# A change to a kernel

A Trainium2 kernel in raw Bass. Each change is traced through the code before it is run; then its result is given, and at the end why.

## The inputs

From the reference program:

~~~python
kernel_name = 'mk_cond_seq_d4_seqx_r4_11be6b'
~~~

The reference program's inputs, by name, type and shape:

~~~text
x: float32 [16, 256, 288]
cond_1152: float32 [16, 288]
L0_cond_P: float32 [288, 64]
L0_cond_W: float32 [2016, 288]
L0_cond_b: float32 [2016]
L1_cond_W_qkv: float32 [288, 864]
L1_cond_b_qkv: float32 [864]
L1_cond_W_proj: float32 [288, 288]
L1_cond_b_proj: float32 [288]
L1_cond_W_fc1: float32 [288, 1152]
L1_cond_b_fc1: float32 [1152]
L1_cond_W_fc2: float32 [1152, 288]
L1_cond_b_fc2: float32 [288]
L1_cond_W_ada: float32 [288, 1728]
L1_cond_b_ada: float32 [1728]
L2_cond_qkv_w: float32 [288, 864]
L2_cond_qkv_b: float32 [864]
L2_cond_out_w: float32 [288, 288]
L2_cond_out_b: float32 [288]
L2_cond_w1: float32 [288, 1152]
L2_cond_b1: float32 [1152]
L2_cond_w2: float32 [1152, 288]
L2_cond_b2: float32 [288]
L2_cond_ada_w: float32 [288, 1728]
L2_cond_ada_b: float32 [1728]
L3_cond_w_qkv: float32 [288, 864]
L3_cond_b_qkv: float32 [864]
L3_cond_w_proj: float32 [288, 288]
L3_cond_b_proj: float32 [288]
L3_cond_w_fc1: float32 [288, 1152]
L3_cond_b_fc1: float32 [1152]
L3_cond_w_fc2: float32 [1152, 288]
L3_cond_b_fc2: float32 [288]
L3_cond_w_ada: float32 [288, 1728]
L3_cond_b_ada: float32 [1728]
~~~

## The kernel

This version passes the check below. Parts that the changes do not touch are left out, as marked.

~~~python
from contextlib import ExitStack
import concourse.bass as bass
from concourse import mybir
F32 = mybir.dt.float32
F32R = mybir.dt.float32r
ALU = mybir.AluOpType
ACT = mybir.ActivationFunctionType
AX = mybir.AxisListType
P = 128
B, T, C = 16, 256, 288
R = 64
L = 3
H = 16
HD = C // H
KC, NCH = 96, 3
FF = 4 * C
NPAIR = B // 2
SQUARINGS = 8
EPS = 1e-6
MOD_KINDS = (0, 3, 1, 4)
STACK = KC + 2
STACK_LOW = slice(R, KC + 1)
MOD_WIDTH = 2 * P + KC
GATE_START = 4 * MOD_WIDTH
ADA = GATE_START + 2 * C
NG = H // 4
NF = FF // P
QK_ROWS, QK_TILES = 7 * HD, 5
PAIR = 2 * HD
V_START = QK_ROWS * QK_TILES
IN_COLS = V_START + C
QK_USES, UP_USES = 3, 5
PAIR_ROWS, SHIFTED_ROWS = 6 * HD, 6 * HD + 2
SCALE = float(HD) ** -0.5
TILES = 4
TILE_COLS = 2 * MOD_WIDTH
SKEW_COLS = 256
WIDE = 8
PHASES = R // WIDE + 1
ROWS = WIDE + 1
def rotation_setup(nc, dram, keep):
    return
def apply_rotation(nc, dram, keep):
    return
def prepare(nc, dram, keep, early):
    mods, ident = keep["mods"], keep["ident"]
    with ExitStack() as ctx:
        def sb(name, shape, dt=F32):
            return ctx.enter_context(nc.sbuf_tensor(name, shape, dt))
        def sem(name):
            return ctx.enter_context(nc.semaphore(f"{name}_early"))
        def psum(name, shape):
            return ctx.enter_context(nc.psum_tensor(name, shape, F32))
        GATE_PART = 2 * C // TILES
        ROW_COLS = MOD_WIDTH + GATE_PART
        XF = 2 * C
        BOTH = R + WIDE
        TOP, GRAM, ALL = slice(0, R), slice(R, P), slice(0, P)
        TOP_COLS, GRAM_COLS = slice(WIDE, BOTH), slice(0, R)
        cond = sb("cond", [KC, NCH, B])
        silu_c = sb("silu_c", [KC + 1, NCH, B])
        w_ada = sb("w_ada", [KC + 1, 2, NCH, ADA])
        g_rot = sb("rotations", [P, NPAIR, C])
        ef_all = sb("skew_ef", [P, NPAIR * 2 * R])
        v_rot = ef_all[:, :].rearrange("p (q c) -> p q c", c=SKEW_COLS)
        ef = ef_all[:, :].rearrange("p (n m c) -> p n m c", n=NPAIR, m=2)
        a_raw = sb("a_rows", [P, NPAIR, R])
        skew_mask = sb("skew_mask", [P, R])
        a_pos = sb("a_pos", [P, NPAIR, R])
        a_neg = sb("a_neg", [P, NPAIR, R])
        powers = sb("powers", [P, NPAIR, 2, R])
        odd = sb("odd", [P, NPAIR, R])
        even = sb("even", [P, NPAIR, R])
        mod_rows = sb("mod_rows", [P, L, ROW_COLS])
        one = sb("one", [P, 1])
        p_t = sb("p_t", [R, C])
        p_nat = sb("p_nat", [KC, NCH, R])
        unit = sb("unit", [P, BOTH])
        low = sb("low", [P, BOTH])
        mask = sb("mask", [P, BOTH, ROWS])
        eye = sb("eye", [P, WIDE * WIDE])
        block_ones = sb("block_ones", [P, P])
        both = sb("both", [P, 2 * R])
# ... lines 84 to 90 stand in the diff
        spread = sb("spread", [P, WIDE, WIDE])
# ... lines 92 to 98 stand in the diff
        inv_norm = sb("inv_norm", [R, 2, R])
        diag = sb("diag", [R, R])
        inv_beta = sb("inv_beta", [R, 1])
        c_low = sb("c_low", [R, R])
        c_mat = sb("c_mat", [R, R])
        c_t = sb("c_t", [R, 2, R])
        c_twice = sb("c_twice", [P, R])
        u_t = sb("u_t", [P, C])
        x_t = sb("x_t", [KC, 2, NCH, T])
        shared = sb("w_rot_x", [P, R * R * NCH])
        w_rot = [shared[0:KC + 1, n * 1024 * NCH:(n + 1) * 1024 * NCH].rearrange("k (c e) -> k c e", c=NCH) for n in range(4)]
        x_all = shared[:, 0:B * XF].rearrange("p (s t c) -> p s t c", s=B, t=2)
        z_all = shared[:, B * XF:B * XF + NPAIR * T].rearrange("p (n t) -> p n t", t=T)
        f_c = shared[:, B * XF + NPAIR * T:B * XF + NPAIR * (T + R)].rearrange("p (n c) -> p n c", c=R)
        chain_a = psum("chain_a", [P, 512])
        chain_b = psum("chain_b", [P, 512])
        ps_a = psum("ps_a", [P, 512])
        ps_b = psum("ps_b", [P, 512])
        ada_ps = psum("ada_ps", [P, 2, 512])
        xt_ps = psum("xt_ps", [P, 2, 512])
        s_cond = sem("s_cond")
        s_ident = sem("s_ident")
        s_unit = sem("s_unit")
        s_low = sem("s_low")
        s_skew_mask = sem("s_skew_mask")
        s_p = sem("s_p")
        s_p_t = sem("s_p_t")
        s_basis = sem("s_basis")
        s_wada = [sem(f"s_wada{l}") for l in range(L)]
        s_wrot = [sem(f"s_wrot{n}") for n in range(4)]
        s_x = [sem(f"s_x{n}") for n in range(3)]
        s_init = sem("s_init")
        s_fixed = sem("s_fixed")
        s_eye = sem("s_eye")
        s_table = sem("s_table")
        s_ready = sem("s_ready")
        s_twin = sem("s_twin")
        s_silu = sem("s_silu")
        s_skew_ps = sem("s_skew_ps")
        s_v = sem("s_v")
        s_v_st = [sem("s_v_st_sp"), sem("s_v_st_pool")]
        s_a_ld = [sem("s_a_ld_sp"), sem("s_a_ld_pool")]
        s_a_pos = sem("s_a_pos")
        s_a_neg = sem("s_a_neg")
        s_product = sem("s_product")
        s_power = sem("s_power")
        s_odd = sem("s_odd")
        s_even = sem("s_even")
        s_exp = sem("s_exp")
        s_square_ps = sem("s_square_ps")
        s_rows_ps = sem("s_rows_ps")
        s_rows = sem("s_rows")
        s_mods_ps = sem("s_mods_ps")
        s_mods = sem("s_mods")
        s_gates_st = sem("s_gates_st")
        s_xt_ps = sem("s_xt_ps")
        s_xt = sem("s_xt")
        s_z_ps = sem("s_z_ps")
        s_z = sem("s_z")
# ... lines 158 to 165 stand in the diff
        s_whole = sem("s_whole")
        s_whole_a = sem("s_whole_a")
        s_whole_b = sem("s_whole_b")
        s_whole_t = sem("s_whole_t")
        s_spread = sem("s_spread")
        s_eight = sem("s_eight")
        s_both_ps = sem("s_both_ps")
        s_tile = sem("s_tile")
        s_own = sem("s_own")
        s_both = sem("s_both")
        s_reset = sem("s_reset")
        s_norm = sem("s_norm")
        s_norm_col = sem("s_norm_col")
        s_diag = sem("s_diag")
        s_c_low = sem("s_c_low")
        s_c_mat = sem("s_c_mat")
        s_c_ps = sem("s_c_ps")
        s_c_t = sem("s_c_t")
        s_c_twice = sem("s_c_twice")
        s_u_ps = sem("s_u_ps")
        s_u = sem("s_u")
        s_fc_ps = sem("s_fc_ps")
        s_fc = sem("s_fc")
        s_g_ps = sem("s_g_ps")
        s_g = sem("s_g")
        s_d_ps = sem("s_d_ps")
        s_out = sem("s_out")
        block = ctx.enter_context(nc.Block())
        LAST = PHASES - 1
        FILLS = 4 * SQUARINGS
        GROUPS = ((0, 4), (4, 10), (10, B))
        SQUARES = {5: range(0, 8), 6: range(8, 17), 7: range(17, 26), 8: range(26, FILLS)}
        PAIRS = {2: (0,), 3: (1,), 4: (2, 3), 5: (4,), 6: (5,), 7: (6,), 8: (7,)}
        POWERS_AT = 3
        def x_group(s):
            return [n for n, (a, b) in enumerate(GROUPS) if a <= s < b][0]
        def pairs_of(f):
            return slice(2 * (f % 4), 2 * (f % 4) + 2)
        def halves_of(k):
            return GRAM if k == 0 else TOP if k == LAST else ALL
        def in_block(k):
            return slice(WIDE * k, WIDE * k + WIDE)
        a_view = dram["v_scratch"].rearrange("(n two) (i j) -> two i n j", two=2, i=R)
        def skew_store(engine, q, half):
            engine.wait_ge(s_v, q + 1)
            for i in (2 * half, 2 * half + 1):
                n = TILES * q + i
                engine.dma_start(dram["v_scratch"][:, n * SKEW_COLS:(n + 1) * SKEW_COLS],
                                 v_rot[32 * i:32 * i + B, q, :]).then_inc(s_v_st[half], 16)
        def skew_load(engine, q, half):
            for stored in s_v_st:
                engine.wait_ge(stored, 32 * (q + 1))
            rows = slice(R // 4 * q, R // 4 * (q + 1))
            engine.dma_start(a_raw[half * R + rows.start:half * R + rows.stop, :, :], a_view[half, rows]).then_inc(s_a_ld[half], 16)
        @block.sync
        def _(sp):
            sp.dma_start(p_nat[:, :, :], dram["p_nat"]).then_inc(s_p, 16)
            sp.dma_start(cond[:, :, :], dram["cond_t"]).then_inc(s_cond, 16)
            for n in range(4):
                part = slice(n * 1024, (n + 1) * 1024)
                sp.dma_start(w_rot[n][0:KC, :, :], dram["w_rot"][0:KC, :, part]).then_inc(s_wrot[n], 16)
                sp.dma_start(w_rot[n][KC:KC + 1, NCH - 1, :], dram["w_rot"][KC:KC + 1, NCH - 1, part]).then_inc(s_wrot[n], 16)
                if n == 0:
                    sp.dma_start(ident[:, :], dram["ident"]).then_inc(s_ident, 16)
                    sp.dma_start(both[TOP, TOP_COLS], dram["p_t"][:, 0:R]).then_inc(s_p_t, 16)
                    sp.dma_start(both[GRAM, R:2 * R], dram["ident"][0:R, 0:R]).then_inc(s_p_t, 16)
            sp.dma_start(skew_mask[:, :], dram["skew_mask"]).then_inc(s_skew_mask, 16)
            sp.dma_start(p_t[:, :], dram["p_t"]).then_inc(s_basis, 16)
            for q in range(4):
                skew_store(sp, q, 0)
# ... lines 236 to 259 left out
        def _(pool):
# ... lines 261 to 267 left out
            for n, h in enumerate((TOP, GRAM)):
# ... lines 269 to 279 left out
            G.tensor_scalar(rstd[:, 0, :], mean_var[:, :, 1], EPS, None, ALU.add).then_inc(early["s_pow"], 1)
# ... lines 281 to 283 left out
        def _(act):
            A = nc.scalar.activation
            for h, cols in ((GRAM, GRAM_COLS), (TOP, TOP_COLS)):
                act.dma_start(unit[h, cols], dram["ident"][0:R, 0:R]).then_inc(s_unit, 16)
                act.dma_start(low[h, cols], dram["lower"][:, 1, :]).then_inc(s_low, 16)
            act.wait_ge(s_low, 32)
            act.wait_ge(s_fixed, 1)
            act.wait_ge(s_init, 2)
            A(mask[:, :, WIDE], low[:, :], ACT.Copy).then_inc(s_ready, 1)
            act.wait_ge(s_eye, 2)
            act.wait_ge(s_unit, 32)
            def identity_part(k):
                A(tiles[:, k % 2, 0:WIDE, WIDE:2 * WIDE], eye[:, :].rearrange("p (r c) -> p r c", c=WIDE), ACT.Copy).then_inc(s_reset, 1)
                A(tiles[:, k % 2, WIDE, WIDE:2 * WIDE], unit[:, in_block(k)], ACT.Copy).then_inc(s_reset, 1)
            identity_part(0)
            identity_part(1)
            for n in range(2):
                A(whole[:, n, :], unit[:, :], ACT.Copy).then_inc(s_ready, 1)
            act.wait_ge(s_cond, 16)
            A(silu_c[0:KC, :, :], cond[:, :, :], ACT.Silu).then_inc(s_silu, 1)
            act.wait_ge(s_silu, 1)
            A(gram_norm[TOP, 0:1], unit[TOP, 0:1], ACT.Sqrt).then_inc(s_table, 1)
            for half in range(2):
                A(twin[:, half, :], unit[TOP, TOP_COLS], ACT.Copy).then_inc(s_twin, 1)
            def constant_stacks():
                k_stack, v_sb = early["k_stack"], early["v_sb"]
                act.wait_ge(s_init, 3)
                A(v_sb[:, :, :, :].rearrange("p k h d -> p (k h d)"), one[:, 0:1].to_broadcast([P, 2 * H * 32]), ACT.Copy)\
                    .then_inc(early["s_init"], 1)
                for u in (0, 4):
                    A(k_stack[:, u:u + 4, :, :].rearrange("p u n t -> p (u n t)"),
                      one[:, 0:1].to_broadcast([P, 8 * T]), ACT.Copy, scale=0.0).then_inc(early["s_kinit"], 1)
            def constant_rows():
                act.wait_ge(early["s_kinit"], 2)
                act.wait_ge(s_ident, 16)
                k_stack, rows = early["k_stack"], slice(P - 32, P)
                for par in range(2):
                    for u in (0, 4):
                        A(k_stack[rows, u:u + 4, par, :], one[rows, 0:1].unsqueeze(2).to_broadcast([32, 4, T]), ACT.Copy,
                          scale=ident[rows, PAIR_ROWS + par:PAIR_ROWS + par + 1]).then_inc(early["s_kinit"], 1)
            def high_weights(n):
                act.wait_ge(early["s_stage"][n], 16)
                for high, _, full in early["conversion"](n, slice(0, early["pieces"][n]["rows"])):
                    last = A(high, full, ACT.Copy)
                last.then_inc(early["s_v_high"], 2)
            def skew_out(q):
                act.wait_ge(s_skew_ps, q + 1)
                at = q // 2 * SKEW_COLS
                A(v_rot[:, q, :], ada_ps[:, q % 2, at:at + SKEW_COLS], ACT.Copy).then_inc(s_v, 1)
            def transposed_out(s):
                act.wait_ge(s_xt_ps, s + 1)
                if s >= 2:
                    act.wait_ge(s_z_ps, s // 2)
                A(x_t[:, s % 2, 0:2, :], xt_ps[0:KC, 0, :].rearrange("p (c t) -> p c t", t=T), ACT.Copy).then_inc(s_xt, 1)
                A(x_t[:, s % 2, 2, :], xt_ps[0:KC, 1, 0:T], ACT.Copy).then_inc(s_xt, 1)
            def in_space_out(n):
                act.wait_ge(s_z_ps, n + 1)
                A(z_all[:, n, :], xt_ps[:, 1, T:2 * T], ACT.Copy).then_inc(s_z, 1)
            def pair_out(n):
                transposed_out(2 * n)
                transposed_out(2 * n + 1)
                in_space_out(n)
            def powers_out(n):
                act.wait_ge(s_product, n + 1)
                A(powers[:, :, n, :], (ps_a, ps_b)[n][:, :].rearrange("p (n c) -> p n c", c=R), ACT.Copy).then_inc(s_power, 1)
            def mod_rows_out(l):
                act.wait_ge(s_rows_ps, l + 1)
                A(mod_rows[:, l, 0:MOD_WIDTH], ada_ps[:, 0, 0:MOD_WIDTH], ACT.Copy).then_inc(s_rows, 1)
                A(mod_rows[:, l, MOD_WIDTH:ROW_COLS], ada_ps[:, 1, 0:GATE_PART], ACT.Copy).then_inc(s_rows, 1)
            def mods_out(l):
                act.wait_ge(s_mods_ps, l + 1)
                out = ada_ps[:, 0, 0:NCH * P].rearrange("p (c k b) -> p k c b", c=NCH, b=32)
                here = slice(l * B, (l + 1) * B)
                for rows, c in ((slice(0, P), slice(0, 2)), (slice(0, KC), slice(2, 3))):
                    for k in range(4):
# ... lines 359 to 369 stand in the diff
            def both_out(k):
                act.wait_ge(s_own, k + 2)
                if k + 1 == LAST:
                    A(c_low[:, :], chain_b[GRAM, P + R:2 * P], ACT.Copy).then_inc(s_c_low, 1)
                    return
                A(both[TOP, TOP_COLS], chain_b[TOP, P + WIDE:P + BOTH], ACT.Copy).then_inc(s_both, 1)
                A(both[GRAM, :], chain_b[GRAM, P:2 * P], ACT.Copy).then_inc(s_both, 1)
            def reset(k):
                if k + 2 <= LAST:
                    A(whole[:, k % 2, in_block(k)], unit[:, in_block(k)], ACT.Copy).then_inc(s_ready, 1)
                    identity_part(k + 2)
            for k in range(PHASES):
                if k == 0:
                    constant_stacks()
                    skew_out(0)
                if k == 1:
                    constant_rows()
                    skew_out(1)
                    skew_out(2)
                    a, b = GROUPS[0]
                    act.dma_start(x_all[:, a:b, :, :], dram["x"][a:b].rearrange("s p t c -> p s t c")).then_inc(s_x[0], 16)
                if k == 2:
                    skew_out(3)
                if k == POWERS_AT:
                    powers_out(0)
                    powers_out(1)
                for n in PAIRS.get(k, ()):
                    pair_out(n)
                if k == 2:
                    act.wait_ge(s_a_pos, 1)
                    A(a_neg[:, :, :], a_pos[:, :, :], ACT.Copy, scale=-1.0).then_inc(s_a_neg, 1)
                if k in (6, 7, 8):
                    high_weights(k - 6)
                if k == LAST:
                    mod_rows_out(0)
                    mods_out(0)
                if k < LAST:
                    norms(k)
                    whole_t_out(k)
                    both_out(k)
                    reset(k)
            mod_rows_out(1)
            act.wait_ge(s_u_ps, 1)
            A(u_t[:, :], ps_b[:, 0:C], ACT.Copy).then_inc(s_u, 1)
            mods_out(1)
            for n in range(NPAIR):
                act.wait_ge(s_g_ps, n + 1)
                A(g_rot[:, n, :], xt_ps[:, n % 2, 0:C], ACT.Copy).then_inc(s_g, 1)
                if n == 4:
                    mod_rows_out(2)
                if n == 5:
                    mods_out(2)
        @block.tensor
        def _(pe):
            mm = nc.tensor.matmul
            pe.wait_ge(s_p, 16)
            for c in range(NCH):
                last = mm(ps_a[GRAM, GRAM_COLS], p_nat[:, c, :], p_nat[:, c, :], start=c == 0, stop=c == NCH - 1,
                          tile_position=(0, R))
            last.then_inc(s_gram_ps, 1)
            def halves(out, lhs, rhs):
                for h in (TOP, GRAM):
                    last = mm(out[h], lhs[h], rhs[h], start=True, stop=True, tile_position=(h.start, h.start))
                return last
            def transposed_whole(k, bank):
                for h, cols in ((TOP, TOP_COLS), (GRAM, GRAM_COLS)):
                    last = mm(bank[h, cols], whole[h, k % 2, cols], ident[h, h], start=True, stop=True,
                              tile_position=(h.start, h.start))
                return last
            def next_rows(k):
                pe.wait_ge(s_spread, k + 1)
                h = halves_of(k)
                mm(chain_a[h, P:P + R], block_ones[h, h], spread[h, :, :].rearrange("p r c -> p (r c)"), start=True, stop=True,
                   tile_position=(h.start, h.start)).then_inc(s_eight, 1)
            def change_phase(k):
# ... lines 445 to 451 left out
                mm(chain_b[TOP, P + WIDE:P + BOTH], whole_t[TOP, TOP_COLS], both[TOP, TOP_COLS], start=True, stop=True,
                   tile_position=(0, 0))
                mm(chain_b[GRAM, P:2 * P], whole_t[GRAM, GRAM_COLS], both[GRAM, :], start=True, stop=True,
# ... lines 455 to 535 left out
            for k in range(PHASES):
# ... lines 537 to 549 left out
                    product(ps_b, powers[:, :, 0, :], powers[:, :, 0, :])
                    high_powers()
                    transposed(2 * n + 1)
                    in_space(n)
                if k == POWERS_AT + 1:
                    pe.wait_ge(s_odd, 3)
                    product(ada_ps[:, 0, :], a_neg, odd)
                if k not in SQUARES and k != POWERS_AT:
                    for n in PAIRS.get(k, ()):
                        pair_in_space(n)
                for i, f in enumerate(SQUARES.get(k, ())):
                    square(f)
                    for n in PAIRS[k]:
                        if i == 1:
                            transposed(2 * n)
                        if i == 3:
                            transposed(2 * n + 1)
                        if i == 5:
                            in_space(n)
                if k == LAST:
                    modulation_rows(0)
                    modulation_columns(0)
                if k < LAST:
                    change_phase(k)
            pe.wait_ge(s_twin, 2)
            pe.wait_ge(s_c_mat, 1)
            mm(chain_a[TOP, 256:256 + P], c_mat[:, :], twin[:, :, :], start=True, stop=True).then_inc(s_c_ps, 1)
            mm(chain_b[:, 256:256 + R], twin[:, :, :], c_mat[:, :], start=True, stop=True).then_inc(s_c_ps, 1)
            modulation_rows(1)
            pe.wait_ge(s_c_t, 1)
            pe.wait_ge(s_basis, 16)
            pe.wait_ge(s_exp, 2 + FILLS)
            mm(ps_b[:, 0:C], c_t[:, :, :], p_t[:, :], start=True, stop=True).then_inc(s_u_ps, 1)
            pe.wait_ge(s_c_twice, 1)
            for n in range(NPAIR):
                last = halves(ps_a[:, n * R:(n + 1) * R], ef[:, n, 0, :], c_twice[:, :])
            last.then_inc(s_fc_ps, 1)
            modulation_columns(1)
            pe.wait_ge(s_u, 1)
            pe.wait_ge(s_fc, 1)
            pe.wait_ge(s_z, NPAIR)
            def rotation(n):
                if n >= 2:
                    pe.wait_ge(s_g, n - 1)
                halves(xt_ps[:, n % 2, 0:C], f_c[:, n, :], u_t[:, :]).then_inc(s_g_ps, 1)
            d_bank = (chain_a[:, 0:C], chain_b[:, 0:C], ps_a[:, 0:C], ps_b[:, 0:C])
            def difference(s, t):
                i, h = 2 * s + t, slice(s % 2 * R, (s % 2 + 1) * R)
                if i >= 4:
                    pe.wait_ge(s_out, i - 3)
                mm(d_bank[i % 4], z_all[h, s // 2, t * P:(t + 1) * P], g_rot[h, s // 2, :], start=True, stop=True)\
                    .then_inc(s_d_ps, 1)
            rotation(0)
            rotation(1)
            for n in range(NPAIR):
                if n + 2 < NPAIR:
                    rotation(n + 2)
                pe.wait_ge(s_g, n + 1)
                for s in (2 * n, 2 * n + 1):
                    for t in range(2):
                        difference(s, t)
                if n == 2:
                    modulation_rows(2)
                if n == 3:
                    modulation_columns(2)
        @block.vector
        def _(dve):
            V = nc.vector
            V.memset(low[TOP, 0:WIDE], 0.0)
            V.memset(low[GRAM, R:BOTH], 0.0).then_inc(s_init, 1)
# ... lines 620 to 627 stand in the diff
                return tiles[:, k % 2, :, :]
            dve.wait_ge(s_init, 3)
            dve.wait_ge(s_unit, 32)
            dve.wait_ge(s_gram_ps, 1)
            V.tensor_tensor(spread[GRAM, :, :], unit[GRAM, in_block(0)].unsqueeze(2).to_broadcast([R, WIDE, WIDE]),
                            ps_a[GRAM, in_block(0)].unsqueeze(1).to_broadcast([R, WIDE, WIDE]), ALU.mult).then_inc(s_spread, 1)
            V.tensor_copy(tile(0)[GRAM, WIDE, 0:WIDE], ps_a[GRAM, in_block(0)]).then_inc(s_own, 1)
            V.tensor_copy(both[GRAM, GRAM_COLS], ps_a[GRAM, GRAM_COLS]).then_inc(s_start, 1)
            V.memset(silu_c[KC:KC + 1, :, :], 1.0)
            V.memset(ada_ps[:, :, :], 0.0).then_inc(s_init, 1)
            def blocks(bank):
                return bank[:, :].rearrange("p (n c) -> p n c", c=R)
            def high(n, m):
                return (ps_a, ps_b)[n][:, :].rearrange("p (n m c) -> p n m c", n=4, m=2)[:, :, m, :]
            def signed():
                dve.wait_ge(s_a_ld[0], 64)
                dve.wait_ge(s_a_ld[1], 64)
                dve.wait_ge(s_skew_mask, 16)
                V.tensor_tensor(a_pos[:, :, :], a_raw[:, :, :], skew_mask[:, :].unsqueeze(1).to_broadcast([P, NPAIR, R]),
                                ALU.mult).then_inc(s_a_pos, 1)
            def odd_low():
                dve.wait_ge(s_power, 2)
                V.scalar_tensor_tensor(out=odd[:, :, :], in0=powers[:, :, 0, :], scalar=20.0, in1=powers[:, :, 1, :],
                                       op0=ALU.mult, op1=ALU.add).then_inc(s_odd, 1)
            def even_low():
                V.scalar_tensor_tensor(out=even[:, :, :], in0=powers[:, :, 0, :], scalar=12.0, in1=powers[:, :, 1, :],
                                       op0=ALU.mult, op1=ALU.add).then_inc(s_even, 1)
            def odd_high(n):
                here = odd[:, 4 * n:4 * n + 4, :]
                dve.wait_ge(s_odd, 1)
                dve.wait_ge(s_product, 3 + n)
                V.scalar_tensor_tensor(out=here, in0=high(n, 0), scalar=1 / 42, in1=here, op0=ALU.mult, op1=ALU.add).then_inc(s_odd, 1)
            def even_sixth(n):
                here = even[:, 4 * n:4 * n + 4, :]
                dve.wait_ge(s_even, 1)
                dve.wait_ge(s_product, 3 + n)
                V.scalar_tensor_tensor(out=here, in0=high(n, 0), scalar=1 / 30, in1=here, op0=ALU.mult, op1=ALU.add).then_inc(s_even, 1)
            def even_eighth(n):
                here = even[:, 4 * n:4 * n + 4, :]
                dve.wait_ge(s_even, 2 + n)
                V.scalar_tensor_tensor(out=here, in0=high(n, 1), scalar=1 / 1680, in1=here, op0=ALU.mult, op1=ALU.add).then_inc(s_even, 1)
            def odd_part():
                dve.wait_ge(s_product, 5)
                V.scalar_tensor_tensor(out=odd[:, :, :], in0=ada_ps[:, 0, :].rearrange("p (n c) -> p n c", c=R), scalar=1 / 120,
                                       in1=a_pos[:, :, :], op0=ALU.mult, op1=ALU.add).then_inc(s_odd, 1)
            def exponential(m):
                dve.wait_ge(s_odd, 4)
                dve.wait_ge(s_even, 5)
                V.scalar_tensor_tensor(out=ef[:, :, m, :], in0=even[:, :, :], scalar=1 / 24, in1=odd[:, :, :],
                                       op0=ALU.mult, op1=(ALU.add, ALU.subtract)[m]).then_inc(s_exp, 1)
            def squared(f):
                dve.wait_ge(s_square_ps, f + 1)
                here = ef[:, pairs_of(f), :, :].rearrange("p n m c -> p (n m c)")
                V.scalar_tensor_tensor(out=here, in0=here, scalar=2.0, in1=(ps_a, ps_b)[f % 2][:, 0:256],
                                       op0=ALU.mult, op1=ALU.add).then_inc(s_exp, 1)
            def inverse_norms():
                dve.wait_ge(s_norm, 2 * LAST)
                V.reciprocal(inv_norm[:, 0, :], norm[TOP, TOP_COLS]).then_inc(s_diag, 1)
            def inverse_norms_diagonal():
                dve.wait_ge(s_diag, 1)
                V.tensor_tensor(inv_norm[:, 1, :], inv_norm[:, 0, :], unit[TOP, TOP_COLS], ALU.mult).then_inc(s_diag, 1)
            GAP_A, GAP_B = WIDE, WIDE + 1
            between = {(2, 6): (signed,), (3, 5): (odd_low,), (3, 6): (even_low,),
                       (3, GAP_A): (lambda: odd_high(0),), (3, GAP_B): (lambda: odd_high(1),),
                       (4, 0): (lambda: even_sixth(0),), (4, 1): (lambda: even_sixth(1),), (4, 2): (lambda: even_eighth(0),),
                       (4, 3): (lambda: even_eighth(1),), (4, 4): (odd_part,), (4, 5): (lambda: exponential(0),),
                       (4, 6): (lambda: exponential(1),)}
            places = [(5, i) for i in (*range(1, 7), GAP_A, GAP_B)]
            places += [(k, i) for k in (6, 7) for i in (*range(7), GAP_A, GAP_B)]
            places += [(8, i) for i in range(6)]
            DONE = len(places)
            def fill(k, i):
                for work in between.get((k, i), ()):
                    work()
                if (k, i) in places:
                    squared(places.index((k, i)))
            def tile_rows(k):
                h = halves_of(k)
                dve.wait_ge(s_eight, k + 1)
                V.tensor_copy(tile(k)[h, 0:WIDE, 0:WIDE], chain_a[h, P:P + R].rearrange("p (r c) -> p r c", c=WIDE)).then_inc(s_tile, 1)
            def tile_own(k):
                h = halves_of(k)
                dve.wait_ge(s_both_ps, k)
# ... lines 711 to 747 stand in the diff
                dve.wait_ge(s_step, 15 * k + 2 * i + 1)
                V.scalar_tensor_tensor(out=current[h, (i + 1) % 2, rows], in0=factor[h, rows, i], scalar=tile(k)[h, i, i + 1:i + 2],
                                       in1=tile(k)[h, rows, i + 1], op0=ALU.mult, op1=ALU.add).then_inc(s_next, 1)
            def outer_product(k, i):
                h, rows, n = halves_of(k), slice(i + 1, ROWS), WIDE - i
                width = h.stop - h.start
                V.tensor_tensor(outer[h, rows, :], factor[h, rows, i].unsqueeze(2).to_broadcast([width, n, WIDE]),
                                tile(k)[h, i, i + 1:i + 1 + WIDE].unsqueeze(1).to_broadcast([width, n, WIDE]), ALU.mult).then_inc(s_outer, 1)
            def whole_columns(k):
                h = halves_of(k)
                dve.wait_ge(s_step, 15 * k + 15)
                V.scalar_tensor_tensor(out=whole[h, k % 2, in_block(k)], in0=tile(k)[h, WIDE - 1, WIDE:2 * WIDE],
                                       scalar=factor[h, WIDE, WIDE - 1:WIDE], in1=tile(k)[h, WIDE, WIDE:2 * WIDE],
                                       op0=ALU.mult, op1=ALU.add).then_inc(s_whole, 1)
            def column_norms(k):
                dve.wait_ge(s_norm, 2 * k + 2)
                V.scalar_tensor_tensor(out=norm_col[TOP, (k + 1) % 2, :, :], in0=factor[GRAM, :, :], scalar=-1.0,
                                       in1=gram_norm[GRAM, :].unsqueeze(1).to_broadcast([R, ROWS, WIDE]),
                                       op0=ALU.mult, op1=ALU.mult).then_inc(s_norm_col, 1)
            def spread_rows(k):
                h = halves_of(k)
                width = h.stop - h.start
                dve.wait_ge(s_whole_a, k)
                if k >= 2:
                    dve.wait_ge(s_both, 2 * k - 2)
                V.tensor_tensor(spread[h, :, :], chain_a[h, in_block(k)].unsqueeze(2).to_broadcast([width, WIDE, WIDE]),
                                both[h, in_block(k)].unsqueeze(1).to_broadcast([width, WIDE, WIDE]), ALU.mult).then_inc(s_spread, 1)
            tile_rows(0)
            dve.wait_ge(s_ready, 1)
            for k in range(PHASES):
                dve.wait_ge(s_reset, 2 * k + 2)
# ... lines 779 to 785 stand in the diff
                        tile_own(k)
                    turned(k, i)
                    if i:
                        update(k, i - 1)
                    inverse_pivot(k, i)
                    factors(k, i)
                    if i < WIDE - 1:
                        next_column(k, i)
                        if (k, i) != (LAST, WIDE - 2):
                            outer_product(k, i)
                        fill(k, i)
                if k == LAST:
                    break
                dve.wait_ge(s_ready, 3 + max(k - 1, 0))
                whole_columns(k)
                fill(k, GAP_A)
                if k == 0:
                    dve.wait_ge(s_p_t, 32)
                    dve.wait_ge(s_start, 1)
                spread_rows(k + 1)
                column_norms(k)
                fill(k, GAP_B)
            inverse_norms()
            inverse_norms_diagonal()
            dve.wait_ge(s_sign, WIDE * PHASES)
            dve.wait_ge(s_diag, 2)
            V.scalar_tensor_tensor(out=diag[:, :], in0=sign[TOP, TOP_COLS], scalar=-1.0, in1=inv_norm[:, 1, :],
                                   op0=ALU.mult, op1=ALU.mult).then_inc(s_diag, 1)
            dve.wait_ge(s_diag, 3)
            V.tensor_reduce(out=inv_beta[:, :], in_=diag[:, :], axis=AX.X, op=ALU.add).then_inc(s_diag, 1)
            dve.wait_ge(s_diag, 4)
            dve.wait_ge(s_c_low, 1)
            V.tensor_scalar(c_mat[:, :], c_low[:, :], inv_beta[:, :], None, ALU.mult).then_inc(s_c_mat, 1)
            def low_weights(n):
                dve.wait_ge(early["s_v_high"], 2 * n + 2)
                for high, low_part, full in early["conversion"](n, early["pieces"][n]["low_rows"]):
                    last = V.tensor_tensor(low_part, full, high.bitcast(F32), ALU.subtract)
                last.then_inc(early["s_v_low"], 2)
            low_weights(0)
            dve.wait_ge(s_c_ps, 1)
            V.tensor_copy(c_t[:, :, :].rearrange("p n c -> p (n c)"), chain_a[TOP, 256:256 + P]).then_inc(s_c_t, 1)
            dve.wait_ge(s_c_ps, 2)
            V.tensor_copy(c_twice[:, :], chain_b[:, 256:256 + R]).then_inc(s_c_twice, 1)
            low_weights(1)
            dve.wait_ge(s_fc_ps, 1)
            V.tensor_copy(f_c[:, :, :].rearrange("p n c -> p (n c)"), ps_a[:, :]).then_inc(s_fc, 1)
            low_weights(2)
            d_bank = (chain_a[:, 0:C], chain_b[:, 0:C], ps_a[:, 0:C], ps_b[:, 0:C])
            x_in, stats, mean_var, rstd, x_hat = (early[n] for n in ("x_in", "stats", "mean_var", "rstd", "x_hat"))
            def rotated(s):
                for h in range(2):
                    i = 2 * s + h
                    out = x_all[:, s, h, :] if s else x_in[:, h, :]
                    dve.wait_ge(s_d_ps, i + 1)
                    V.tensor_tensor(out, d_bank[i % 4], x_all[:, s, h, :], ALU.add).then_inc(s_out, 1)
            rotated(0)
            rotated(1)
            dve.wait_ge(s_out, 2)
            for t in range(2):
                V.bn_stats(out=stats[:, t, :], in_=x_in[:, t, :]).then_inc(early["s_stats"], 1)
            rotated(2)
            dve.wait_ge(early["s_stats"], 2)
            for t in range(2):
                V.bn_aggr(out=mean_var[:, t, :], in_=stats[:, t, :]).then_inc(early["s_var"], 1)
            for s in range(3, 8):
                rotated(s)
            dve.wait_ge(early["s_var"], 2)
            dve.wait_ge(early["s_rstd"], 1)
            for t in range(2):
                for out, part in ((x_hat[:, t, 0:C], x_in[:, t, :]),
                                  (x_hat[:, t, C:MOD_WIDTH].rearrange("p (n c) -> p n c", n=2),
                                   x_in[:, t, 2 * P:C].unsqueeze(1).to_broadcast([P, 2, C - 2 * P]))):
                    V.tensor_scalar(out, part, mean_var[:, t, 0:1], rstd[:, 1, t:t + 1], ALU.subtract, ALU.mult)\
# ... lines 859 to 861 left out
def layers(nc, dram, keep):
    dram["sum_scratch"] = nc.dram_tensor("sum_scratch", (4, 2 * 512), F32, kind="Internal").ap()
    ident, mods = keep["ident"], keep["mods"]
    with ExitStack() as ctx:
        def sb(name, shape, dt=F32):
            return ctx.enter_context(nc.sbuf_tensor(name, shape, dt))
        def sem(name):
            return ctx.enter_context(nc.semaphore(name))
# ... lines 870 to 973 left out
        def conversion(n, rows, part=None):
# ... lines 975 to 1167 left out
        def _(pool):
# ... lines 1169 to 1173 left out
            def inverse_deviation(order, it):
                pool.wait_ge(s_var[order], 2 * it + 2)
                pool.sem_inc(s_tick[1], 1)
                nc.gpsimd.tensor_scalar(rstd[:, 0, :], mean_var[:, :, 1], EPS, None, ALU.add).then_inc(s_pow[order], 1)
# ... lines 1178 to 1216 left out
            def half_step(l, b):
# ... lines 1218 to 1239 left out
                for half in range(2):
                    pool.wait_ge(s_o, 2 * it + half + 1)
                    tt(o_full[:, half, :], o_full[:, half, :], inv_sum[:, half, :], ALU.mult).then_inc(s_o_norm, 1)
# ... lines 1243 to 1253 left out
            def add_attention(it):
                pool.wait_ge(s_xmid, 16 * it + 16)
                for t in range(2):
                    pool.wait_ge(s_proj_gated, 2 * it + t + 1 + PRE)
                    tt(x_one[:, t, :], x_mid[:, t, :], gated[:, t, :], ALU.add).then_inc(s_x_one, 1)
# ... lines 1259 to 1267 left out
            def add_mlp(it, t):
# ... lines 1269 to 1271 left out
                tt(x_out[:, t, :], x_one[:, t, :], gated[:, t, :], ALU.add).then_inc(s_x_out, 1)
# ... lines 1273 to 1283 left out
        def _(act):
# ... lines 1285 to 1299 left out
            def attention_modulate(it, chunks, a_before, m_before):
# ... lines 1301 to 1308 left out
                for c in chunks:
# ... lines 1310 to 1312 left out
                    for tile, done in ((h_full, s_h_a), (h_att[0], s_hhi_a)):
                        evict(tile[0:rows, c, :], bank[0:rows, (c % 2) * T:(c % 2 + 1) * T], ACT.Identity,
                              scale=mods[0:rows, 2, c, bass.ds(it, 1)], bias=mods[0:rows, 0, c, bass.ds(it, 1)])\
# ... lines 1316 to 1332 left out
            def negate_maxima(it):
                act.wait_ge(s_max_ps, it + 1 + PRE)
                act.wait_ge(s_neg_st, 32 * it + 16)
                evict(neg_max[:, :], att_ps[0:H, 0:T], ACT.Copy, scale=-1.0).then_inc(s_neg, 1)
# ... lines 1337 to 1339 left out
            def exponentials(it, u):
# ... lines 1341 to 1343 left out
                evict(probs[:, u % 4, :, :, :], scores[u % 2][:, :, :, :], ACT.Exp, scale=SCALE)\
# ... lines 1345 to 1681 left out
        def _(dve):
# ... lines 1683 to 1689 left out
            def norm(order, it, x_tile, ready, done):
# ... lines 1691 to 1698 left out
            def x_hats(order, it, x_tile, done):
                dve.wait_ge(s_var[order], 2 * it + 2)
                dve.wait_ge(s_rstd[order], it + 1)
                for t in range(2):
                    for out, part in ((x_hat[:, t, 0:C], x_tile[:, t, :]),
                                      (x_hat[:, t, C:MOD_WIDTH].rearrange("p (n c) -> p n c", n=2),
                                       x_tile[:, t, 2 * P:C].unsqueeze(1).to_broadcast([P, 2, C - 2 * P]))):
                        nc.vector.tensor_scalar(out, part, mean_var[:, t, 0:1], rstd[:, 1, t:t + 1],
                                                ALU.subtract, ALU.mult).then_inc(done, 1)
            def attention_norm(it):
# ... lines 1709 to 1711 left out
                norm(0, it, x_in, ready, s_xhat_a)
# ... lines 1713 to 1747 left out
            def inverse(it):
                dve.wait_ge(s_sum, 16 * it + 16)
                nc.vector.reciprocal(inv_few[:, :], sums[:, :]).then_inc(s_inv, 1)
            def normalise(it):
                dve.wait_ge(s_inv_ld, 64 * it + 64)
                dve.wait_ge(s_proj, 2 * it + PRE)
                for half in range(2):
                    tt(o_att[0][:, half, :], o_full[:, half, :], inv_sum[:, half, :], ALU.mult).then_inc(s_o, 1)
            def gate_projection(it):
                dve.wait_ge(s_gate_a, 16 * it + 16)
                for t in range(2):
                    dve.wait_ge(s_proj, 2 * it + t + 1 + PRE)
                    dve.wait_ge(s_x_out, 2 * it - 1 + t + PRE2)
                    tt(gated[:, t, :], token_bank[t][:, 0:C], gate_a[:, :], ALU.mult).then_inc(s_proj_gated, 1)
            def mlp_norm(it):
                norm(1, it, x_one, lambda t: dve.wait_ge(s_x_one, 2 * it + t + 1 + PRE), s_xhat_m)
            def mlp_modulate(it, h_before):
                dve.wait_ge(s_hlo_a, h_before)
                for c in range(NCH):
# ... lines 1767 to 1770 left out
                    nc.vector.tensor_scalar(h_full[0:rows, c, :], bank[0:rows, (c % 2) * T:(c % 2 + 1) * T],
                                            mods[0:rows, 3, c, bass.ds(it, 1)], mods[0:rows, 1, c, bass.ds(it, 1)],
                                            ALU.mult, ALU.add).then_inc(s_h_m, 1)
# ... lines 1774 to 1777 left out
            def gate_down(it, t):
# ... lines 1779 to 1781 left out
                tt(gated[:, t, :], token_bank[t][:, 0:C], gate_f[:, :], ALU.mult).then_inc(s_down_gated, 1)
# ... lines 1783 to 1914 left out
        def sb(name, shape):
            return ctx.enter_context(nc.sbuf_tensor(name, shape, F32))
# ... lines 1917 to 1938 left out
~~~

## The check

Each version is built for the chip and then run in the instruction-level simulator with its race detector on. The run must end, and the outputs must be finite and agree with the reference within bounds. A version can fail by a data race, a semaphore race, a deadlock, NaN or inf, wrong values, a read of memory that it has not written, or a refusal by the build. The simulator fills memory that was never written with NaN and refuses most reads of bytes that still belong to an earlier tile.

## Change 1, to the kernel above

~~~diff
--- before.py
+++ after.py
@@ -84,7 +84,7 @@
         tiles = sb("tiles", [P, 2, ROWS, 2 * WIDE])
         whole = sb("whole", [P, 2, BOTH])
         current = sb("current", [P, 2, ROWS])
-        turn = sb("turn", [P, 2, ROWS])
+        turn = sb("turn", [P, 2, WIDE * ROWS])
         factor = sb("factor", [P, ROWS, WIDE])
         outer = sb("outer", [P, ROWS, WIDE])
         norm_col = sb("norm_col", [P, 2, ROWS, WIDE])
@@ -92,7 +92,6 @@
         whole_t = sb("whole_t", [P, BOTH])
         recip = sb("recip", [P, 2])
         sign = sb("sign", [P, BOTH])
-        pivot = sb("pivot", [P, BOTH])
         norm = sb("norm", [P, BOTH])
         gram_norm = sb("gram_norm", [P, WIDE])
         twin = sb("twin", [R, 2, R])
@@ -158,8 +157,8 @@
         s_gram_ps = sem("s_gram_ps")
         s_start = sem("s_start")
         s_sign = sem("s_sign")
-        s_pivot = sem("s_pivot")
-        s_ratio = sem("s_ratio")
+        s_turn = sem("s_turn")
+        s_recip = sem("s_recip")
         s_step = sem("s_step")
         s_next = sem("s_next")
         s_outer = sem("s_outer")
@@ -359,11 +358,12 @@
                         A(mods[rows, k, c, here], out[rows, k, c, 0:B], ACT.Identity,
                           bias=one[rows, :] if k >= 2 else 0.0).then_inc(s_mods, 1)
             def norms(k):
-                act.wait_ge(s_pivot, WIDE * (k + 1))
-                A(norm[TOP, in_block(k + 1)], pivot[GRAM, in_block(k)], ACT.Sqrt, scale=0.5).then_inc(s_norm, 1)
+                act.wait_ge(s_turn, WIDE * (k + 1))
+                pivots = turn[GRAM, k % 2, 0:WIDE * ROWS:ROWS + 1]
                 if k >= 1:
                     act.wait_ge(s_norm_col, k)
-                A(gram_norm[GRAM, :], pivot[GRAM, in_block(k)], ACT.Sqrt, scale=0.5).then_inc(s_norm, 1)
+                A(gram_norm[GRAM, :], pivots, ACT.Sqrt, scale=0.5).then_inc(s_norm, 1)
+                A(norm[TOP, in_block(k + 1)], pivots, ACT.Sqrt, scale=0.5).then_inc(s_norm, 1)
             def whole_t_out(k):
                 act.wait_ge(s_whole_b, k + 1)
                 A(whole_t[:, :], chain_b[:, 0:BOTH], ACT.Copy).then_inc(s_whole_t, 1)
@@ -620,8 +620,8 @@
             V.memset(unit[TOP, 0:WIDE], 0.0)
             V.memset(unit[GRAM, R:BOTH], 0.0).then_inc(s_init, 1)
             V.memset(norm_col[:, :, :, :], 0.0)
-            V.memset(norm[GRAM, :], 0.0)
             V.memset(factor[:, :, :], 0.0)
+            V.memset(factor[GRAM, :, :].rearrange("p r c -> p (r c)")[:, 0:WIDE * WIDE:WIDE + 1], -1.0)
             V.memset(one[:, :], 1.0)
             V.memset(chain_b[:, 0:BOTH], 0.0).then_inc(s_init, 1)
             def tile(k):
@@ -711,37 +711,34 @@
                 V.tensor_copy(tile(k)[h, WIDE, 0:WIDE], chain_b[h, P + WIDE * k:P + WIDE * k + WIDE]).then_inc(s_own, 1)
             def column_of(k, i):
                 return tile(k)[:, :, 0] if i == 0 else current[:, i % 2, :]
-            def sign_and_pivot(k, i):
+            def sign_of(k, i):
                 n, h = WIDE * k + i, halves_of(k)
                 alpha = column_of(k, i)[h, i:i + 1]
                 dve.wait_ge(*((s_tile, k + 1) if i == 0 else (s_next, 7 * k + i)))
                 V.tensor_scalar(sign[h, n:n + 1], alpha, 0.0, 0.5, ALU.is_ge, ALU.subtract).then_inc(s_sign, 1)
-                if (k, i) == (LAST, WIDE - 1):
-                    return
-                if k and i == 0:
-                    dve.wait_ge(s_norm, 2 * k - 1)
-                dve.wait_ge(s_sign, n + 1)
-                V.scalar_tensor_tensor(out=pivot[h, n:n + 1], in0=alpha, scalar=sign[h, n:n + 1], in1=norm[h, n:n + 1],
-                                       op0=ALU.mult, op1=ALU.add).then_inc(s_pivot, 1)
             def update(k, i):
                 h, rows, cols = halves_of(k), slice(i + 1, ROWS), slice(i + 1, i + 1 + WIDE)
                 dve.wait_ge(s_outer, 7 * k + i + 1)
                 V.tensor_tensor(tile(k)[h, rows, cols], tile(k)[h, rows, cols], outer[h, rows, :], ALU.add).then_inc(s_step, 1)
+            def turned_rows(k, i, rows):
+                return turn[halves_of(k), k % 2, ROWS * i + rows.start:ROWS * i + rows.stop]
             def turned(k, i):
-                n, h, rows = WIDE * k + i, halves_of(k), slice(i + 1, ROWS)
+                n, h, rows = WIDE * k + i, halves_of(k), slice(i, ROWS)
                 if i == 0:
                     dve.wait_ge(s_own, k + 1)
                     dve.wait_ge(s_norm_col, k)
-                V.scalar_tensor_tensor(out=turn[h, i % 2, rows], in0=column_of(k, i)[h, rows], scalar=sign[h, n:n + 1],
-                                       in1=norm_col[h, k % 2, rows, i], op0=ALU.mult, op1=ALU.add).then_inc(s_ratio, 1)
+                    dve.wait_ge(s_norm, 2 * max(k - 1, 0))
+                dve.wait_ge(s_sign, n + 1)
+                V.scalar_tensor_tensor(out=turned_rows(k, i, rows), in0=column_of(k, i)[h, rows], scalar=sign[h, n:n + 1],
+                                       in1=norm_col[h, k % 2, rows, i], op0=ALU.mult, op1=ALU.add).then_inc(s_turn, 1)
             def inverse_pivot(k, i):
                 n, h = WIDE * k + i, halves_of(k)
-                dve.wait_ge(s_pivot, n + 1)
-                V.reciprocal(recip[h, i % 2:i % 2 + 1], pivot[h, n:n + 1]).then_inc(s_ratio, 1)
+                dve.wait_ge(s_turn, n + 1)
+                V.reciprocal(recip[h, i % 2:i % 2 + 1], turned_rows(k, i, slice(i, i + 1))).then_inc(s_recip, 1)
             def factors(k, i):
                 n, h, rows = WIDE * k + i, halves_of(k), slice(i + 1, ROWS)
-                dve.wait_ge(s_ratio, 2 * n + 2)
-                V.scalar_tensor_tensor(out=factor[h, rows, i], in0=turn[h, i % 2, rows], scalar=recip[h, i % 2:i % 2 + 1],
+                dve.wait_ge(s_recip, n + 1)
+                V.scalar_tensor_tensor(out=factor[h, rows, i], in0=turned_rows(k, i, rows), scalar=recip[h, i % 2:i % 2 + 1],
                                        in1=mask[h, n, rows], op0=ALU.mult, op1=ALU.mult).then_inc(s_step, 1)
             def next_column(k, i):
                 h, rows = halves_of(k), slice(i + 1, ROWS)
@@ -779,7 +776,7 @@
                 if k:
                     tile_rows(k)
                 for i in range(WIDE):
-                    sign_and_pivot(k, i)
+                    sign_of(k, i)
                     if (k, i) == (LAST, WIDE - 1):
                         break
                     if k and i == 0:
~~~

### Trace

1. Hunks in order.
- `turn` grows from [P, 2, 9] to [P, 2, 72].
- `pivot` [P, 72] goes.
- `s_pivot` and `s_ratio` become `s_turn` and `s_recip`.
- ACT's `norms` reads a strided `pivots` view of `turn[GRAM, k % 2]`, and the two writes swap order.
- The memset of `norm[GRAM]` goes; a memset of -1.0 on a strided part of `factor[GRAM]` arrives.
- `sign_and_pivot` becomes `sign_of`; `turned` starts at row i, `inverse_pivot` reads `turn`, and `factors` waits on `s_recip`.
- The call in the phase loop is renamed.

2. Space: `turn` adds 2 * 63 * 4 = 504 bytes per partition and `pivot` frees 288, so the net is +216 bytes. The total cannot be formed from the printed lines. Growth is small.

3. Is the -1 pattern the diagonal? `factor` is [ROWS=9, WIDE=8], so element (r, c) sits at 8r + c and the diagonal at 9r. `0:WIDE * WIDE:WIDE + 1` is 0:64:9, giving 0, 9, ..., 63: eight elements, (0,0) to (7,7). With the usual slice meaning the count is 8. `factors` writes `rows = slice(i + 1, ROWS)` of column i, strictly below the diagonal, so the -1s survive every phase in GRAM.

4. Does the new pivot equal the old one? The old TOP pivot was `alpha * sign + norm[TOP, n]`, with norm = Sqrt(0.5 * pivot of GRAM). Now `turned` row i gives `alpha * sign + norm_col[h, k % 2, i, i]`. `column_norms(k)` writes `norm_col[TOP, (k + 1) % 2]` = factor[GRAM] * -1 * gram_norm. On the diagonal that is (-1)(-1) * gram_norm[i], and gram_norm has the same Sqrt(0.5 * pivot). For phase 1, column 0, it is the norm from phase 0, as `norm[TOP, in_block(1)]` was. In GRAM, `norm_col` stays at its memset 0, matching the removed `norm[GRAM]` zeros. The values are equal.

5. Could the -1s disturb other readers? `outer_product` and `next_column` read column i only at rows i+1 onward; `whole_columns` reads (8, 7). `column_norms` is the only printed reader of the diagonal.

6. The `turn` layout: `turned_rows` writes 9i + i to 9i + 8. For i = 0 that is 0..8, for i = 3 it is 30..35, for i = 7 it is 70..71. Pivots sit at 10i, and `0:WIDE * ROWS:ROWS + 1` is 0:72:10, giving 0, 10, ..., 70: eight elements, matching `gram_norm` [64, 8] and `norm[TOP, in_block(k + 1)]`. `factors` reads from 9i + i + 1 on, all written by the same `turned`. No unwritten element is read.

7. Inputs of row i. At i = 0 the column is `tile(k)[:, :, 0]`: rows 0..7 follow `s_tile` in `sign_of`, row 8 follows `s_own, k + 1`. At i = 3 it is `current[:, 1, 3:9]`, written by `next_column(k, 2)` with rows slice(3, 9) into parity (2 + 1) % 2 = 1; `sign_of` waited `s_next, 7k + 3`. `turned` now waits `s_sign, n + 1` itself, replacing the wait in the removed block. `norm_col` is covered by `s_norm_col, k`, met by `column_norms(k - 1)`.

8. Counts. Each `turned` raises `s_turn` once: after phase 0 it is 8, after phase 4 it is 40, after phase 7 it is 64, and phase 8 adds seven. `norms(k)` waits 8(k + 1), at most 64. `inverse_pivot` waits n + 1, raised by the instruction at n. `s_recip` rises once per step, so `factors` waiting n + 1 sees its own reciprocal; that wait comes after the queue already saw `s_turn`, so `turn` is visible too. `s_step` is untouched: 2i + 1 after factor i, 15 per phase. `s_sign` still reaches 72, because the break at (8, 7) follows `sign_of`.

9. Can DVE overwrite `turn` under ACT? Phase k reuses parity k % 2, last read by `norms(k - 2)`. `turned(k, 0)` waits `s_norm, 2 * max(k - 1, 0)`: at k = 2 the value 2 means both reads of `norms(0)`; at k = 8 the value 14 means `norms(6)`. Later steps of the phase follow that wait on the same queue. During phase k + 1, DVE writes the other parity. Ordered.

10. Does the swap in `norms` expose anything? `column_norms(k)` waits `s_norm, 2k + 2`, which needs both writes in either order. The gram_norm write waits `s_norm_col, k`, so the earlier reader is done. `inverse_norms` waits 16 and reads only `norm[TOP, 8:72]`, blocks 1..8, written at k = 0..7. Nothing printed reads `norm[GRAM]` any more.

11. Is there a cycle? `turned(k, 0)` needs `norms(k - 2)`, which needs `s_turn` 8(k - 1) and `column_norms(k - 3)`: all earlier DVE work. `tile_own(k)` still precedes `turned(k, 0)`, so ACT's `both_out` keeps its `s_own`. No cycle.

12. The two adjacent memsets of `factor` overlap on GRAM's diagonal with no semaphore between them. Do they race? Both are on VectorE, whose queue the Trainium skill calls strict FIFO. By its page "VectorE: DVE Perf Modes", an instruction is held until earlier ones finish when its output's start quadrant differs from the last SBUF output's; the first memset starts at partition 0 and the second at 64, so the second is held. On the chip -1 therefore lands last. Whether the race detector credits this is not shown. ACT's `constant_rows` does wait `s_kinit` before overwriting its own `k_stack` rows, which leaves some doubt. Later readers follow `s_init, 3`, raised by a later memset of the same queue.

13. Operand legality: `turned` takes two SBUF tensors that start in the same partition half, with `sign` in that half as well. ACT reads GRAM and writes TOP, as the earlier version did, with a 40-byte step in SBUF. All elements are 4-byte aligned fp32.

14. Weighing: values, counts, reuse and ordering close. The riskiest new reuse is ACT's strided read of `turn`, closed by `dve.wait_ge(s_norm, 2 * max(k - 1, 0))`. The residual risk is the overlapping memset pair, a possible data race if same-engine order is not credited. The forecast is a pass.

Verdict before the run: it passes the check (chance of passing: 73 in 100).

### Result

The version failed with a data race.

~~~text
RaceCondition: Single-core race (core 0)
WRITE(factor) without proper synchronization with prior op WRITE(factor) which is DVE instruction #6, but this WRITE is only synchronized with DVE instructions through #0.
Prior Instruction I-1400 : DVE Memset out=[dt.float32@factor_set:[[72, 128], [1, 72]]] mode=Const constant=0 
Current Instruction I-1401 : DVE Memset out=[dt.float32@factor_set+4608:[[72, 64], [9, 8]]] mode=Const constant=3212836864 
~~~

## Trying a fix

Step 12 found it: I-1400 zeroes all 72 elements of `factor` on 128 partitions, and I-1401 (3212836864 is -1.0) rewrites `[9, 8]` on 64 of them, synchronized only through #0. The repair must order the writes or make them disjoint; disjoint writes leave every `s_init` count alone.

~~~diff
--- before.py
+++ after.py
@@ -621,5 +621,6 @@
             V.memset(unit[GRAM, R:BOTH], 0.0).then_inc(s_init, 1)
             V.memset(norm_col[:, :, :, :], 0.0)
-            V.memset(factor[:, :, :], 0.0)
+            V.memset(factor[TOP, :, :], 0.0)
+            V.memset(factor[GRAM, :, :].rearrange("p r c -> p (r c)").rearrange("p (n w) -> p n w", w=WIDE + 1)[:, :, 1:WIDE + 1], 0.0)
             V.memset(factor[GRAM, :, :].rearrange("p r c -> p (r c)")[:, 0:WIDE * WIDE:WIDE + 1], -1.0)
             V.memset(one[:, :], 1.0)
~~~

The 72 elements form eight groups of nine: the -1.0 memset takes each group's first, the new one the other eight, so all are written once. `tile_rows(0)` and `identity_part(0)` already interleave columns of `tiles` unordered, which suggests element-exact overlap tests. No count or space changes. The `s_init` wait for 3 still follows. Remaining risks are the chained view and a hidden second fault; the `turn`, `recip` and `norm` waits appear closed, so a pass is likely. Chance of passing: 87 in 100.

The patched version passed the check.

The pass confirms that the opening fills of `factor` no longer overlap: TOP, GRAM off the diagonal, and the diagonal each take their own elements. It does not test the added memset alone, and the patched version was not run on a chip. The patch cures the fault without new waits or counts and keeps the whole change, at the price of one more memset. A semaphore wait between the original two memsets would also serve.

## Why change 1 failed

The deciding rule comes from the race detector's message: VectorE queue order alone does not order two overlapping writes. Before the change one memset filled `factor` and no second opening write overlapped it, so none needed a wait.

On a chip only the checker would object, by the VectorE page's held model, which step 12 applies. That page calls this a model. The failing version on a chip: not run.

The trace in hindsight. Step 12 found the right pair and asked the right question, then left it open: "Whether the race detector credits this is not shown." Step 14 ranked it as residual and forecast a pass. The held rule answers what the chip does; it was allowed to lower the weight of what the race detector does, which is a separate question.

Step 12 named only ACT's `s_kinit` wait as a hint. DVE's own code showed more. `odd_high` waits `s_odd, 1` before rewriting `odd`, and `even_eighth` waits `s_even, 2 + n` before rewriting `even`, each after an earlier DVE write. Both also read what they rewrite, so they show that the code waits between dependent DVE instructions, not that it does so for two plain writes. The tail waits `s_diag, 3` before reading `diag`. The other printed opening memsets write disjoint parts: those of `low` and of `unit` go one to the TOP partitions and one to the GRAM partitions. The patched version fills `factor` in disjoint parts too.

These numbers of the trace recount correctly: +216 bytes, the stride of 10 in `pivots`, and the `s_turn`, `s_recip` and `s_norm` values.

To carry over. When a change adds a VectorE write over part of a buffer that an earlier VectorE instruction fills, look for a semaphore wait between the two, or make the writes disjoint. Judge the race detector separately from the chip's held rule, which may protect the pair in silicon without satisfying the check.
